# A change to a kernel

A Trainium2 kernel in raw Bass. Each change is traced through the code before it is run; then its result is given, and at the end why.

## The inputs

From the reference program:

~~~python
kernel_name = 'mk_seq_postln_d1_jaxref_r4_e8eba2'
~~~

The reference program's inputs, by name, type and shape:

~~~text
L0_attn_x: float32 [1, 4096, 512]
L0_attn_Wq: float32 [512, 512]
L0_attn_Wk: float32 [512, 512]
L0_attn_Wv: float32 [512, 512]
L0_attn_Wg: float32 [512, 512]
L0_attn_Wp: float32 [512, 512]
L0_ffn_W_up: float32 [2048, 512]
L0_ffn_W_gate: float32 [2048, 512]
L0_ffn_W_down: float32 [512, 2048]
~~~

## The kernel

This version passes the check below. Parts that the changes do not touch are left out, as marked.

~~~python
from contextlib import ExitStack
import numpy as np
import concourse.bass as bass
import concourse.mybir as mybir
from concourse.alu_op_type import AluOpType as ALU
ACT = mybir.ActivationFunctionType
AX = mybir.AxisListType
F32 = mybir.dt.float32
F32R = mybir.dt.float32r
F16 = mybir.dt.float16
I32 = mybir.dt.int32
P = 128
TOKENS, D, E = 4096, 512, 2048
KT = D // P
ET = E // P
CHUNKS = TOKENS // P
UNROLL = 4
BLOCK = 512
BLOCKS = TOKENS // BLOCK
TT = BLOCK // P
PIECE = 1024
MATS = 3
PIECES = MATS * D * E // (P * PIECE)
PER_MAT = PIECES // MATS
PER_STEP = PIECES // UNROLL
ROW_SCALE = 64.0
W_SCALE = 256.0
H_SCALE = 8.0
RMS_EPS = float(np.finfo(np.float32).eps)
LN_EPS = 1e-5
QUANT_EPS = 1e-8
EXPONENT_BITS = 0x7F800000
K_, Q_, G_, V_, OUT_ = range(5)
def at(i, p):
    i = i + p // UNROLL
    p = p % UNROLL
    return i * UNROLL + p, i * 2 + p // 2, i, p
def build(nc, x, w_attn, w_ffn, out):
    ctx = ExitStack()
    phase_a = ExitStack()
    def sem(name):
        return ctx.enter_context(nc.semaphore(name))
    def sb(name, shape, dt, where=ctx):
        return where.enter_context(nc.sbuf_tensor(name, shape, dt))
    y_dram = nc.dram_tensor("y_dram", (CHUNKS, P, D), F32, kind="Internal").ap()
    yh_dram = nc.dram_tensor("yh_dram", (CHUNKS, P, D), F16, kind="Internal").ap()
    yl_dram = nc.dram_tensor("yl_dram", (CHUNKS, P, D), F16, kind="Internal").ap()
    codes = sb("codes", [P, MATS * ET, D], F16)
# ... lines 49 to 60 left out
    w_proj = sb("w_proj", [P, 4, 2, KT, D], F16, phase_a)
    w_out = [sb(f"w_out_{n}", [P, KT, D], F32R, phase_a) for n in ("hi", "lo")]
    stage = sb("stage", [P, 4, PIECE], F32, phase_a)
    below = sb("below", [P, PIECE], F16, phase_a)
    kv = [sb(f"kv_{n}", [P, KT, D], F32R, phase_a) for n in ("hi", "lo")]
# ... lines 66 to 73 left out
    kT = [sb(f"kT_{n}", [P, KT, P], F32R, phase_a) for n in ("hi", "lo")]
    kN = [sb(f"kN_{n}", [P, D], F32R, phase_a) for n in ("hi", "lo")]
    vN = [sb(f"vN_{n}", [P, D], F32R, phase_a) for n in ("hi", "lo")]
    s_cross = sb("s_cross", [P, P], F32, phase_a)
    s_sum = sb("s_sum", [P, P], F32, phase_a)
    sT32 = sb("sT32", [P, P], F32, phase_a)
    sT = [sb(f"sT_{n}", [P, P], F32R, phase_a) for n in ("hi", "lo")]
    gate_t = sb("gate_t", [P, D], F32, phase_a)
    og32 = sb("og32", [P, D], F32, phase_a)
    ogT = [sb(f"ogT_{n}", [P, KT, P], F32R, phase_a) for n in ("hi", "lo")]
    u32 = sb("u32", [P, D], F32, phase_a)
    y32 = sb("y32", [P, D], F32, phase_a)
    yhl = sb("yhl", [P, 2, D], F16, phase_a)
    squares = sb("squares", [P, D], F16, phase_a)
    junk = sb("junk", [P, PIECE], F16, phase_a)
    causal = sb("causal", [P, P], F32, phase_a)
    ident = sb("ident", [P, P], F32, phase_a)
    wmax = sb("wmax", [P, 4], F32, phase_a)
    wmax_all = sb("wmax_all", [P, 4], F32, phase_a)
    wpow = sb("wpow", [P, 4], F32, phase_a)
    winv = sb("winv", [P, 4], F32, phase_a)
    wscale = sb("wscale", [P, 4], F32, phase_a)
    wunscale = sb("wunscale", [P, 4], F32, phase_a)
    msum = sb("msum", [P, 4], F32, phase_a)
    msum_all = sb("msum_all", [P, 4], F32, phase_a)
    ssq = sb("ssq", [P, 2], F32, phase_a)
    rms = sb("rms", [P, 2], F32, phase_a)
    phase_a.close()
    def raw_weight(n):
        return codes[:, 8 * n:8 * n + 8, :].bitcast(F32).rearrange("p a b -> p (a b)")
    res = [sb(f"res{b}", [P, TT, D], F32) for b in range(2)]
    silu_u = sb("silu_u", [P, 2, BLOCK], F32)
    h32 = sb("h32", [P, BLOCK], F32)
    hT = [sb(f"hT_{n}", [P, 2, BLOCK], F16) for n in ("hi", "lo")]
    state = [ctx.enter_context(nc.psum_tensor(f"state{t}", [P, D], F32)) for t in range(4)]
    work = [ctx.enter_context(nc.psum_tensor(f"work{t}", [P, D], F32)) for t in range(4)]
    USES = 10
    TQ, TK, PK, SC, PQ, OO, TOG, PG, WP, PV = range(USES)
    def bank(p, use):
        return work[(USES * p + use) % 4]
    def bank_of(p, end):
        return (lambda use: state[{TQ: 0, TK: 1, SC: 2, OO: 3, TOG: 0, WP: 1}[use]]) if end else (lambda use: bank(p, use))
    consts_ready = sem("consts_ready")
    passed = sem("passed")
    fill_done = sem("fill_done")
    w_loaded = [sem(f"w_loaded{n}") for n in range(5)]
    wmax_ready, wmax_all_ready = sem("wmax_ready"), sem("wmax_all_ready")
    small = sem("small")
    whi_ready, wlo_ready, w_out_ready = sem("whi_ready"), sem("wlo_ready"), sem("w_out_ready")
    piece_loaded = [sem(f"piece_loaded{s}") for s in range(4)]
    abs_done, msum_ready, msum_all_ready, thr_ready = (sem(n) for n in ("abs_done", "msum_ready", "msum_all_ready", "thr_ready"))
    below_ready, piece_coded = sem("below_ready"), sem("piece_coded")
    x_loaded = [sem(f"x_loaded{s}") for s in range(UNROLL)]
    ssq_ready, ms_ready, rms_ready = sem("ssq_ready"), sem("ms_ready"), sem("rms_ready")
    xhi_ready, xlo_ready = sem("xhi_ready"), sem("xlo_ready")
    xT_loaded = [sem(f"xT_loaded{s}") for s in range(2)]
    pk_done, pq_done, pg_done, pv_done = (sem(n) for n in ("pk_done", "pq_done", "pg_done", "pv_done"))
    k_ready, q_ready, g_ready, v_ready = (sem(n) for n in ("k_ready", "q_ready", "g_ready", "v_ready"))
    tq_done, tk_done, tog_done = (sem(n) for n in ("tq_done", "tk_done", "tog_done"))
# ... lines 133 to 138 left out
        sem(n) for n in ("s_done", "s_crossed", "s_summed", "s_masked", "shi_ready", "slo_ready"))
# ... lines 140 to 150 left out
        sem(n) for n in ("z_read", "stats2_ready", "mv2_ready", "vareps2_ready", "rstd2_ready"))
    out_ready = sem("out_ready")
    out_stored = [sem(f"out_stored{b}") for b in range(2)]
    block = ctx.enter_context(nc.Block())
    def carry(engine):
        engine.sem_inc(passed, 1)
    @block.sync
    def _(sp):
        def load_weight(n):
            sp.dma_start(raw_weight(n), w_attn[n]).then_inc(w_loaded[n], 16)
        def load_x(i, p):
            c, _, _, slot = at(i, p)
            sp.dma_start(x32[:, slot, :], x[c]).then_inc(x_loaded[slot], 16)
        def load_piece(t, slot):
            sp.dma_start(stage[:, slot, :], w_ffn[t]).then_inc(piece_loaded[slot], 16)
        def transpose_x(i, p):
            c, _, _, slot = at(i, p)
            sp.wait_ge(xhi_ready, c + 1)
            carry(sp)
            sp.dma_start(xnT[:, slot % 2, 0], xn[:, 0, :], transpose=True).then_inc(xT_loaded[slot % 2], 16)
            sp.wait_ge(xlo_ready, c + 1)
            carry(sp)
            sp.dma_start(xnT[:, slot % 2, 1], xn[:, 1, :], transpose=True).then_inc(xT_loaded[slot % 2], 16)
        def store_y(i, p):
            c, _, _, _ = at(i, p)
            sp.wait_ge(y_ready, c + 1)
            carry(sp)
            sp.dma_start(y_dram[c], y32[:]).then_inc(y_stored, 16)
            sp.wait_ge(yhi_ready, c + 1)
            carry(sp)
            sp.dma_start(yh_dram[c], yhl[:, 0, :]).then_inc(y_stored, 16)
            sp.wait_ge(ylo_ready, c + 1)
            carry(sp)
            sp.dma_start(yl_dram[c], yhl[:, 1, :]).then_inc(y_stored, 16)
        def load_transposed(b, slot):
            for part, src in enumerate((yh_dram, yl_dram)):
                sp.dma_start(yT[slot][:, part], src[bass.ts(b, TT)].rearrange("t p d -> (t p) d"),
                             transpose=True).then_inc(yT_loaded[slot], 16)
        def load_rows(b, slot):
            sp.dma_start(res[slot][:], y_dram[bass.ts(b, TT)].rearrange("t p d -> p t d")).then_inc(res_loaded[slot], 16)
        def store_block(b, slot):
            sp.wait_ge(out_ready, TT * (b + 1))
            carry(sp)
            sp.dma_start(out[bass.ts(b, TT)].rearrange("t p d -> p t d"), res[slot][:]).then_inc(out_stored[slot], 16)
        def step(i, p, first=False, summing=False, coding=False, last=False):
            c, _, _, _ = at(i, p)
            if summing:
                for t in range(PER_STEP * p, PER_STEP * (p + 1)):
                    if t >= 4:
                        sp.wait_ge(abs_done, t - 3)
                    load_piece(t, t % 4)
            if coding:
                if p == 0:
                    sp.wait_ge(abs_done, PIECES)
                sp.wait_ge(piece_coded, c - UNROLL + 1)
                carry(sp)
                load_piece(c - UNROLL, p)
            if last and p == 1:
                sp.wait_ge(y_stored, 48 * (CHUNKS - UNROLL))
                load_transposed(0, 0)
                load_transposed(1, 1)
            if not first:
                store_y(i, p - 1)
            if not (last and p >= 2):
                sp.wait_ge(pv_done, c + 1)
                carry(sp)
                transpose_x(i, p + 2)
            if not last:
                sp.wait_ge(u_ready, c + 1)
                carry(sp)
                load_x(i, p + UNROLL)
        load_x(0, 0)
        load_weight(K_)
        load_weight(Q_)
        load_x(0, 1)
        transpose_x(0, 0)
        load_weight(G_)
        load_weight(V_)
        load_weight(OUT_)
        load_x(0, 2)
        load_x(0, 3)
        transpose_x(0, 1)
        for p in range(UNROLL):
            step(0, p, first=p == 0, summing=True)
        with sp.Fori(1, CHUNKS // UNROLL - 1) as i:
            for p in range(UNROLL):
                step(i, p, coding=True)
        for p in range(UNROLL):
            step(CHUNKS // UNROLL - 1, p, last=True)
        store_y(CHUNKS // UNROLL - 1, UNROLL - 1)
        sp.wait_ge(y_stored, 48 * CHUNKS)
# ... lines 242 to 254 left out
            sp.dma_start(out[TT * (BLOCKS - 1) + tt], res[1][:, tt, :]).then_inc(out_stored[1], 16)
        sp.wait_ge(out_stored[0], 16 * (BLOCKS // 2))
        sp.wait_ge(out_stored[1], 16 * (BLOCKS // 2 - 1 + TT))
    @block.tensor
    def _(pe):
        PARTS = ((0, 0), (0, 1), (1, 0))
        def project(i, p, which, use, done):
            _, _, _, slot = at(i, p)
            dst = bank(p - 1, use)
            for k in range(KT):
                for n, (a, b) in enumerate(PARTS):
                    mm = pe.matmul(dst[:], xnT[:, slot % 2, a, k, :], w_proj[:, which, b, k, :],
                                   start=n == 0 and k == 0, stop=n == 2 and k == KT - 1)
            mm.then_inc(done, 1)
        def transposes(dst, src, done):
            for k in range(KT):
                mm = pe.transpose(dst[:, k * P:(k + 1) * P], src[:, k * P:(k + 1) * P], ident[:])
            mm.then_inc(done, 1)
        def split_product(dst, lhs, rhs, start, stop):
            for n, (a, b) in enumerate(PARTS):
                mm = pe.matmul(dst, lhs[a], rhs[b], start=start and n == 0, stop=stop and n == 2, skip_group_check=True)
            return mm
        def tiles(t, n):
            return [t[0][:, n, :], t[1][:, n, :]]
        def step(i, p, first=False, last=False):
            c, _, _, _ = at(i, p)
            end = last and p == UNROLL - 1
# ... lines 282 to 313 left out
            if end:
                pe.wait_ge(ogTlo_ready, c)
                pe.wait_ge(piece_coded, UNROLL + PIECES)
                expand(0, 0, 0, GATE)
            else:
# ... lines 319 to 330 left out
            else:
                pe.wait_ge(kNlo_ready, c + 1)
                for t in range(KT):
                    split_product(state[t][:], [part[:, t * P:(t + 1) * P] for part in kN], [vN[0][:], vN[1][:]],
                                  first, True).then_inc(state_done, 1)
                pe.wait_ge(k_ready, c + 2)
            pe.wait_ge(og_ready, c + 1)
# ... lines 338 to 350 left out
            if not end:
                project(i, p + 1, V_, PV, pv_done)
        UP, GATE = 0, 1
        def expand(b, slot, t, which):
            dst, done = (work[t % 2], up_done) if which == UP else (work[2 + t % 2], gate_done)
            for k in range(KT):
                for part in range(2):
                    mm = pe.matmul(dst[:], codes[:, which * ET + t, k * P:(k + 1) * P], yT[slot][:, part, k, :],
                                   start=part == 0 and k == 0, stop=part == 1 and k == KT - 1)
            mm.then_inc(done, 1)
        pe.wait_ge(consts_ready, 3)
        pe.wait_ge(xT_loaded[0], 32)
        for n, (which, use, done) in enumerate(((K_, PK, pk_done), (Q_, PQ, pq_done), (G_, PG, pg_done), (V_, PV, pv_done))):
            pe.wait_ge(wlo_ready, n + 1)
            project(0, 0, which, use, done)
        for p in range(UNROLL):
            step(0, p, first=p == 0)
        with pe.Fori(1, CHUNKS // UNROLL - 1) as i:
            for p in range(UNROLL):
                step(i, p)
        for p in range(UNROLL):
            step(CHUNKS // UNROLL - 1, p, last=True)
        def contract(b, t):
            pe.wait_ge(hlo_ready, b * ET + t + 1)
            for tt in range(TT):
                if t == 0:
                    pe.wait_ge(z_read, TT * b + tt + 1)
                for part in range(2):
                    mm = pe.matmul(state[tt][:], hT[part][:, t % 2, tt * P:(tt + 1) * P], codes[:, 2 * ET + t, :],
                                   start=t == 0 and part == 0, stop=t == ET - 1 and part == 1, skip_group_check=True)
                mm.then_inc(down_done, 1)
        def ffn_block(b, b2, slot, last=False):
            for t in range(ET):
                ahead = (t + 2) % ET
                if not (last and ahead < 2):
                    nb, nslot = (b, slot) if t < ET - 2 else (b + 1, 1 - slot)
                    if t == ET - 2:
                        pe.wait_ge(yT_loaded[1 - slot], 32 * (b2 + slot + 1))
                    pe.wait_ge(h_ready, nb * ET + ahead + 1)
                    expand(nb, nslot, ahead, UP)
                    expand(nb, nslot, ahead, GATE)
                contract(b, t)
# ... lines 393 to 399 left out
    def _(act):
        def square_x(i, p):
            c, _, c4, slot = at(i, p)
            act.wait_ge(x_loaded[slot], 16 * (c4 + 1))
            act.wait_ge(ssq_ready, c)
            act.activation(squares[:], x32[:, slot, :], ACT.Square, accum_out=ssq[:, slot % 2:slot % 2 + 1]).then_inc(ssq_ready, 1)
        def norm_x(i, p):
            c, c2, _, slot = at(i, p)
            act.wait_ge(rms_ready, c + 1)
            if not (isinstance(c, int) and c == 0):
                pc, pc2, _, pslot = at(i, p - 1)
                act.wait_ge(xT_loaded[pslot % 2], 32 * (pc2 + 1))
            act.activation(xn[:, 0, :], x32[:, slot, :], ACT.Copy, scale=rms[:, slot % 2:slot % 2 + 1]).then_inc(xhi_ready, 1)
        def project_k(c, p):
            act.wait_ge(pk_done, c + 1)
            act.wait_ge(kNlo_ready, c)
            act.activation(k32[:], bank(p - 1, PK)[:], ACT.Silu, scale=wunscale[:, K_:K_ + 1]).then_inc(k_ready, 1)
        def project_q(c, p):
            act.wait_ge(pq_done, c + 1)
            act.activation(q32[:], bank(p - 1, PQ)[:], ACT.Silu, scale=wunscale[:, Q_:Q_ + 1]).then_inc(q_ready, 1)
        def project_g(c, p):
            act.wait_ge(pg_done, c + 1)
            act.wait_ge(og_ready, c)
            act.activation(gate_t[:], bank(p - 1, PG)[:], ACT.Tanh, scale=wunscale[:, G_:G_ + 1]).then_inc(g_ready, 1)
        def project_v(c, p):
            act.wait_ge(pv_done, c + 1)
            act.wait_ge(vNlo_ready, c)
            act.activation(v32[:], bank(p - 1, PV)[:], ACT.Silu, scale=wunscale[:, V_:V_ + 1]).then_inc(v_ready, 1)
        def sum_pieces(p, third):
            n = PER_STEP // 3
            for t in range(PER_STEP * p + n * third, PER_STEP * p + n * (third + 1)):
                act.wait_ge(piece_loaded[t % 4], 16 * (t // 4 + 1))
                act.wait_ge(abs_done, t)
                act.activation(junk[:], stage[:, t % 4, :], ACT.Abs, accum_out=asum[:, t:t + 1]).then_inc(abs_done, 1)
        def step(i, p, summing=False, last=False):
            c, _, _, _ = at(i, p)
            nxt = not (last and p == UNROLL - 1)
            my = bank_of(p, not nxt)
            act.wait_ge(tq_done, c + 1)
            act.activation(qT[0], my(TQ)[:].rearrange("p (k t) -> p k t", k=KT), ACT.Copy).then_inc(qThi_ready, 1)
            act.wait_ge(tk_done, c + 1)
            act.activation(kT[0][:], my(TK)[:].rearrange("p (k t) -> p k t", k=KT), ACT.Copy).then_inc(kThi_ready, 1)
            if not (last and p >= 2):
                square_x(i, p + 2)
            if summing:
                sum_pieces(p, 0)
            if nxt:
                project_k(c + 1, p + 1)
            if not (last and p >= 2):
                norm_x(i, p + 2)
            if nxt:
                project_q(c + 1, p + 1)
            if summing:
                sum_pieces(p, 1)
            act.wait_ge(tog_done, c + 1)
            act.activation(ogT[0][:], my(TOG)[:].rearrange("p (k t) -> p k t", k=KT), ACT.Copy).then_inc(ogThi_ready, 1)
            if nxt:
                for t in range(KT):
                    act.wait_ge(state_done, KT * c + t + 1)
                    act.activation(kv[0][:, t, :], state[t][:], ACT.Copy).then_inc(kvhi_ready, 1)
                project_g(c + 1, p + 1)
                if summing:
                    sum_pieces(p, 2)
                project_v(c + 1, p + 1)
        def split_weight(n):
            src = raw_weight(n)
            act.wait_ge(w_loaded[n], 16)
            if n < OUT_:
                act.wait_ge(small, 5 * (n + 1))
                act.activation(w_proj[:, n, 0].rearrange("p k d -> p (k d)"), src, ACT.Copy,
                               scale=wscale[:, n:n + 1]).then_inc(whi_ready, 1)
            else:
                act.activation(w_out[0][:].rearrange("p k d -> p (k d)"), src, ACT.Copy).then_inc(whi_ready, 1)
        square_x(0, 0)
        norm_x(0, 0)
        square_x(0, 1)
        split_weight(K_)
        split_weight(Q_)
        norm_x(0, 1)
        project_k(0, 0)
        split_weight(G_)
        project_q(0, 0)
        split_weight(V_)
        project_g(0, 0)
        split_weight(OUT_)
        project_v(0, 0)
        for p in range(UNROLL):
            step(0, p, summing=True)
        with act.Fori(1, CHUNKS // UNROLL - 1) as i:
            for p in range(UNROLL):
                step(i, p)
        for p in range(UNROLL):
            step(CHUNKS // UNROLL - 1, p, last=True)
        act.wait_ge(small, 30)
        def tile(b, t):
            n = b * ET + t
            act.wait_ge(up_done, n + 1)
            act.wait_ge(h_ready, n + 1)
            act.activation(silu_u[:, t % 2, :], work[t % 2][:], ACT.Silu, scale=ffn_scale[:, 0:1]).then_inc(silu_ready, 1)
            act.wait_ge(h_ready, n + 3)
            if not (isinstance(n, int) and n < 2):
                act.wait_ge(down_done, TT * (n - 1))
            act.activation(hT[0][:, t % 2, :], h32[:], ACT.Copy).then_inc(hhi_ready, 1)
        for t in range(ET):
            tile(0, t)
        with act.Fori(1, BLOCKS) as b:
            for t in range(ET):
                tile(b, t)
    @block.vector
    def _(dve):
        def small_done(n):
            dve.wait_ge(small, n)
        def largest_weight(n):
            dve.wait_ge(w_loaded[n], 16)
            dve.tensor_reduce(wmax[:, n:n + 1], raw_weight(n), AX.X, ALU.max, apply_absolute_value=True).then_inc(wmax_ready, 1)
        def scale_of_weight(n):
            col = slice(n, n + 1)
            dve.wait_ge(wmax_all_ready, n + 1)
            dve.tensor_scalar(wmax_all[:, col], wmax_all[:, col], 2.0 ** -100, None, ALU.max).then_inc(small, 1)
            small_done(5 * n + 1)
            dve.tensor_scalar(wpow[:, col].bitcast(I32), wmax_all[:, col].bitcast(I32), EXPONENT_BITS, None,
                              ALU.bitwise_and).then_inc(small, 1)
            small_done(5 * n + 2)
            dve.reciprocal(winv[:, col], wpow[:, col]).then_inc(small, 1)
            small_done(5 * n + 3)
            dve.tensor_scalar(wscale[:, col], winv[:, col], W_SCALE, None, ALU.mult).then_inc(small, 1)
            dve.tensor_scalar(wunscale[:, col], wpow[:, col], (0.5 if n == G_ else 1.0) / (W_SCALE * ROW_SCALE), None,
                              ALU.mult).then_inc(small, 1)
        def split_weight(n):
            dve.wait_ge(whi_ready, n + 1)
            dve.scalar_tensor_tensor(out=w_proj[:, n, 1].rearrange("p k d -> p (k d)"), in0=raw_weight(n),
                                     scalar=wscale[:, n:n + 1], in1=w_proj[:, n, 0].rearrange("p k d -> p (k d)"),
                                     op0=ALU.mult, op1=ALU.subtract).then_inc(wlo_ready, 1)
        def norm_x(i, p):
            c, _, _, slot = at(i, p)
            dve.wait_ge(xhi_ready, c + 1)
            dve.scalar_tensor_tensor(out=xn[:, 1, :], in0=x32[:, slot, :], scalar=rms[:, slot % 2:slot % 2 + 1],
                                     in1=xn[:, 0, :], op0=ALU.mult, op1=ALU.subtract).then_inc(xlo_ready, 1)
        def split_k(c):
            dve.wait_ge(k_ready, c + 1)
            dve.tensor_copy(kN[0][:], k32[:]).then_inc(kNhi_ready, 1)
            dve.wait_ge(kNhi_ready, c + 1)
            dve.tensor_tensor(kN[1][:], k32[:], kN[0][:].bitcast(F32), ALU.subtract).then_inc(kNlo_ready, 1)
        def split_v(c):
            dve.wait_ge(v_ready, c + 1)
            dve.tensor_copy(vN[0][:], v32[:]).then_inc(vNhi_ready, 1)
            dve.wait_ge(vNhi_ready, c + 1)
            dve.tensor_tensor(vN[1][:], v32[:], vN[0][:].bitcast(F32), ALU.subtract).then_inc(vNlo_ready, 1)
        def low_of(dst, src, hi, hi_ready, value, done):
            dve.wait_ge(hi_ready, value)
            dve.tensor_tensor(dst, src, hi.bitcast(F32), ALU.subtract).then_inc(done, 1)
        def store_norm(i, p):
            c, _, _, _ = at(i, p)
            dve.wait_ge(rstd_ready, c + 1)
            dve.wait_ge(y_stored, 48 * c)
            dve.tensor_scalar(y32[:], u32[:], ln[:, 0, 0:1], rstd[:, 0:1], ALU.subtract, ALU.mult).then_inc(y_ready, 1)
            dve.wait_ge(y_ready, c + 1)
            dve.tensor_scalar(yhl[:, 0, :], y32[:], ROW_SCALE, None, ALU.mult).then_inc(yhi_ready, 1)
            dve.wait_ge(yhi_ready, c + 1)
            dve.scalar_tensor_tensor(out=yhl[:, 1, :], in0=y32[:], scalar=ROW_SCALE, in1=yhl[:, 0, :],
                                     op0=ALU.mult, op1=ALU.subtract).then_inc(ylo_ready, 1)
        def tile(b, t):
            n = b * ET + t
            dve.wait_ge(silu_ready, n + 1)
            dve.wait_ge(gate_done, n + 1)
            dve.wait_ge(hlo_ready, n)
            dve.scalar_tensor_tensor(out=h32[:], in0=silu_u[:, t % 2, :], scalar=ffn_scale[:, 3:4], in1=work[2 + t % 2][:],
                                     op0=ALU.mult, op1=ALU.mult).then_inc(h_ready, 1)
            dve.wait_ge(hhi_ready, n + 1)
            dve.tensor_tensor(hT[1][:, t % 2, :], h32[:], hT[0][:, t % 2, :], ALU.subtract).then_inc(hlo_ready, 1)
        def step(i, p, first=False, coding=False, last=False):
            c, _, _, _ = at(i, p)
            nxt = not (last and p == UNROLL - 1)
            my = bank_of(p, not nxt)
            low_of(qT[1], my(TQ)[:].rearrange("p (k t) -> p k t", k=KT), qT[0], qThi_ready, c + 1, qTlo_ready)
            low_of(kT[1][:], my(TK)[:].rearrange("p (k t) -> p k t", k=KT), kT[0][:], kThi_ready, c + 1, kTlo_ready)
            dve.wait_ge(s_done, c + 1)
            dve.tensor_copy(s_cross[:], my(SC)[:, P:2 * P]).then_inc(s_crossed, 1)
            dve.wait_ge(s_crossed, c + 1)
            dve.tensor_tensor(s_sum[:], my(SC)[:, 0:P], s_cross[:], ALU.add).then_inc(s_summed, 1)
            dve.wait_ge(s_summed, c + 1)
            dve.tensor_tensor(sT32[:], s_sum[:], causal[:], ALU.mult).then_inc(s_masked, 1)
            dve.wait_ge(s_masked, c + 1)
            dve.tensor_copy(sT[0][:], sT32[:]).then_inc(shi_ready, 1)
            dve.wait_ge(shi_ready, c + 1)
            dve.tensor_tensor(sT[1][:], sT32[:], sT[0][:].bitcast(F32), ALU.subtract).then_inc(slo_ready, 1)
            if not first:
                store_norm(i, p - 1)
            if coding:
                dve.wait_ge(piece_loaded[p], 16 * (PER_STEP + i))
                if p == 0:
                    dve.wait_ge(thr_ready, 1)
                dve.wait_ge(piece_coded, c)
                piece = c - UNROLL
                dve.tensor_scalar(below[:], stage[:, p, :], nthr[:, bass.ts(piece, 1)], None, ALU.is_lt).then_inc(below_ready, 1)
                dve.wait_ge(below_ready, piece + 1)
                dve.scalar_tensor_tensor(out=codes[:, bass.ts(piece, 2), :].rearrange("p a b -> p (a b)"),
                                         in0=stage[:, p, :], scalar=thr[:, bass.ts(piece, 1)], in1=below[:],
                                         op0=ALU.is_gt, op1=ALU.subtract).then_inc(piece_coded, 1)
            if not (last and p >= 2):
                norm_x(i, p + 2)
            dve.wait_ge(o_done, c + 1)
            dve.scalar_tensor_tensor(out=og32[:], in0=gate_t[:], scalar=1.0, in1=my(OO)[:],
                                     op0=ALU.add, op1=ALU.mult).then_inc(og_ready, 1)
            low_of(ogT[1][:], my(TOG)[:].rearrange("p (k t) -> p k t", k=KT), ogT[0][:], ogThi_ready, c + 1, ogTlo_ready)
            if nxt:
                for t in range(KT):
                    low_of(kv[1][:, t, :], state[t][:], kv[0][:, t, :], kvhi_ready, KT * c + t + 1, kvlo_ready)
                split_k(c + 1)
            if not nxt:
                tile(0, 0)
            dve.wait_ge(wp_done, c + 1)
            dve.scalar_tensor_tensor(out=u32[:], in0=my(WP)[:], scalar=0.5, in1=x32[:, p % UNROLL, :],
                                     op0=ALU.mult, op1=ALU.add).then_inc(u_ready, 1)
            dve.wait_ge(u_ready, c + 1)
            dve.bn_stats(stats[:], u32[:]).then_inc(stats_ready, 1)
            dve.wait_ge(stats_ready, c + 1)
            carry(dve)
            dve.bn_aggr(ln[:, 0, :], stats[:]).then_inc(mv_ready, 1)
            if nxt:
                split_v(c + 1)
        def thresholds():
            dve.wait_ge(abs_done, PIECES)
            dve.tensor_reduce(msum[:, 0:MATS], asum[:].rearrange("p (m j) -> p m j", m=MATS), AX.X, ALU.add).then_inc(msum_ready, 1)
            dve.wait_ge(msum_all_ready, 1)
            dve.tensor_scalar(ffn_scale[:, 0:MATS], msum_all[:, 0:MATS], 1.0 / (D * E), QUANT_EPS, ALU.mult, ALU.add).then_inc(small, 1)
            small_done(21)
            for m in range(MATS):
                dve.tensor_scalar(nthr[:, m * PER_MAT:(m + 1) * PER_MAT], minus_half[:], ffn_scale[:, m:m + 1], None,
                                  ALU.mult).then_inc(small, 1)
            small_done(24)
            dve.tensor_scalar(thr[:], nthr[:], -1.0, None, ALU.mult).then_inc(thr_ready, 1)
            dve.reciprocal(ffn_scale[:, 5:6], ffn_scale[:, 0:1]).then_inc(small, 1)
            dve.tensor_tensor(ffn_scale[:, 6:7], ffn_scale[:, 0:1], ffn_scale[:, 1:2], ALU.mult).then_inc(small, 1)
            small_done(26)
            dve.tensor_scalar(ffn_scale[:, 3:4], ffn_scale[:, 5:6], 1.0 / (H_SCALE * ROW_SCALE), None, ALU.mult).then_inc(small, 1)
            dve.tensor_tensor(ffn_scale[:, 7:8], ffn_scale[:, 6:7], ffn_scale[:, 2:3], ALU.mult).then_inc(small, 1)
            small_done(28)
            dve.tensor_scalar(ffn_scale[:, 4:5], ffn_scale[:, 7:8], H_SCALE, None, ALU.mult).then_inc(small, 1)
            dve.tensor_scalar(ffn_scale[:, 0:1], ffn_scale[:, 0:1], 1.0 / ROW_SCALE, None, ALU.mult).then_inc(small, 1)
        dve.sem_inc(z_read, TT)
        dve.sem_inc(h_ready, 2)
        dve.sem_inc(piece_coded, UNROLL)
        dve.memset(minus_half[:], -0.5).then_inc(consts_ready, 1)
        largest_weight(K_)
        norm_x(0, 0)
        scale_of_weight(K_)
        largest_weight(Q_)
        split_weight(K_)
        scale_of_weight(Q_)
        largest_weight(G_)
        split_weight(Q_)
        norm_x(0, 1)
        scale_of_weight(G_)
        largest_weight(V_)
        split_weight(G_)
        scale_of_weight(V_)
        split_k(0)
        split_weight(V_)
        split_v(0)
        dve.wait_ge(consts_ready, 3)
        for p in range(UNROLL):
            step(0, p, first=p == 0)
        thresholds()
        with dve.Fori(1, CHUNKS // UNROLL - 1) as i:
            for p in range(UNROLL):
                step(i, p, coding=True)
        for p in range(UNROLL):
            step(CHUNKS // UNROLL - 1, p, last=True)
        def residual(b, b2, slot):
            dve.wait_ge(res_loaded[slot], 16 * (b2 + 1))
            for tt in range(TT):
                dve.wait_ge(down_done, TT * (ET * b + ET - 1) + tt + 1)
                dve.scalar_tensor_tensor(out=res[slot][:, tt, :], in0=state[tt][:], scalar=ffn_scale[:, 4:5],
                                         in1=res[slot][:, tt, :], op0=ALU.mult, op1=ALU.add).then_inc(z_read, 1)
        def norm_stats(b, slot, tts):
            for tt in tts:
                dve.wait_ge(z_read, TT * (b + 1) + tt + 1)
                dve.bn_stats(stats2[:, tt, :], res[slot][:, tt, :]).then_inc(stats2_ready, 1)
        def norm_moments(b):
            for tt in range(TT):
                dve.wait_ge(stats2_ready, TT * b + tt + 1)
                carry(dve)
                bn = dve.bn_aggr(ln2[:, tt, :], stats2[:, tt, :])
            bn.then_inc(mv2_ready, 1)
        def norm_out(b, slot, tts):
            dve.wait_ge(rstd2_ready, b + 1)
            for tt in tts:
                dve.tensor_scalar(res[slot][:, tt, :], res[slot][:, tt, :], ln2[:, tt, 0:1], rstd2[:, tt:tt + 1],
                                  ALU.subtract, ALU.mult).then_inc(out_ready, 1)
        HALVES = (range(TT // 2), range(TT // 2, TT))
        def ffn_block(b, b2, slot, first=False):
            for t in range(ET):
                if not (first and t == 0):
# ... lines 694 to 705 left out
        ffn_block(0, 0, 0, first=True)
# ... lines 707 to 715 left out
    def _(pool):
        pool.memset(causal[:], 1.0).then_inc(fill_done, 1)
        pool.memset(ident[:], 0.0).then_inc(fill_done, 1)
        pool.wait_ge(fill_done, 2)
        pool.affine_select(out=causal[:], in_=causal[:], compare_op=ALU.is_ge, fill=0.0, base=0, pattern=[[1, P]],
                           channel_multiplier=-1).then_inc(consts_ready, 1)
        pool.affine_select(out=ident[:], in_=ident[:], compare_op=ALU.not_equal, fill=1.0, base=0, pattern=[[1, P]],
                           channel_multiplier=-1).then_inc(consts_ready, 1)
        pool.wait_ge(consts_ready, 3)
        def rms_of(i, p):
            c, _, _, slot = at(i, p)
            col = slice(slot % 2, slot % 2 + 1)
            pool.wait_ge(ssq_ready, c + 1)
            carry(pool)
            s2 = ROW_SCALE * ROW_SCALE
            pool.tensor_scalar(ssq[:, col], ssq[:, col], 1.0 / (D * s2), RMS_EPS / s2, ALU.mult, ALU.add).then_inc(ms_ready, 1)
            pool.wait_ge(ms_ready, c + 1)
            pool.tensor_tensor(rms[:, col], ssq[:, col], minus_half[:, 0:1], ALU.pow).then_inc(rms_ready, 1)
        def weight_max(n):
            pool.wait_ge(wmax_ready, n + 1)
            pool.partition_all_reduce(wmax_all[:, n:n + 1], wmax[:, n:n + 1], P, bass.bass_isa.ReduceOp.max).then_inc(wmax_all_ready, 1)
        def rstd_of(c):
            pool.wait_ge(mv_ready, c + 1)
            carry(pool)
            pool.tensor_scalar(ln[:, 0, 1:2], ln[:, 0, 1:2], LN_EPS, None, ALU.add).then_inc(vareps_ready, 1)
            pool.wait_ge(vareps_ready, c + 1)
            pool.tensor_tensor(rstd[:, 0:1], ln[:, 0, 1:2], minus_half[:, 0:1], ALU.pow).then_inc(rstd_ready, 1)
        def step(i, p, last=False):
            c, _, _, _ = at(i, p)
            if not (last and p >= 2):
                rms_of(i, p + 2)
            rstd_of(c)
        rms_of(0, 0)
        weight_max(K_)
        rms_of(0, 1)
        weight_max(Q_)
        weight_max(G_)
        weight_max(V_)
        pool.wait_ge(whi_ready, OUT_ + 1)
        pool.tensor_tensor(w_out[1][:].rearrange("p k d -> p (k d)"), raw_weight(OUT_),
                           w_out[0][:].bitcast(F32).rearrange("p k d -> p (k d)"), ALU.subtract).then_inc(w_out_ready, 1)
        for p in range(UNROLL):
            step(0, p)
        pool.wait_ge(msum_ready, 1)
        pool.partition_all_reduce(msum_all[:, 0:MATS], msum[:, 0:MATS], P, bass.bass_isa.ReduceOp.add).then_inc(msum_all_ready, 1)
        with pool.Fori(1, CHUNKS // UNROLL - 1) as i:
            for p in range(UNROLL):
                step(i, p)
        for p in range(UNROLL):
            step(CHUNKS // UNROLL - 1, p, last=True)
        with pool.Fori(0, BLOCKS) as b:
            pool.wait_ge(mv2_ready, b + 1)
            carry(pool)
            pool.tensor_scalar(ln2[:, :, 1:2], ln2[:, :, 1:2], LN_EPS, None, ALU.add).then_inc(vareps2_ready, 1)
            pool.wait_ge(vareps2_ready, b + 1)
            pool.tensor_tensor(rstd2[:], ln2[:, :, 1], minus_half[:, 0:TT], ALU.pow).then_inc(rstd2_ready, 1)
    ctx.close()
def kernel(**inputs):
# ... lines 774 to 776 left out
    def contraction_first(w):
        o, i = w.shape
        return w.T.reshape(i // P, P, o).transpose(1, 0, 2)
    w_attn = np.stack([contraction_first(f[f"L0_attn_W{n}"]).reshape(P, KT * D) for n in "kqgvp"])
# ... lines 781 to 789 left out
    args = [nc.dram_tensor(n, a.shape, mybir.dt.from_np(a.dtype), kind="ExternalInput").ap() for n, a in arrays.items()]
    out = nc.dram_tensor("out", (CHUNKS, P, D), F32, kind="ExternalOutput").ap()
# ... lines 792 to 795 left out
~~~

## The check

Each version is built for the chip and then run in the instruction-level simulator with its race detector on. The run must end, and the outputs must be finite and agree with the reference within bounds. A version can fail by a data race, a semaphore race, a deadlock, NaN or inf, wrong values, a read of memory that it has not written, or a refusal by the build. The simulator fills memory that was never written with NaN and refuses most reads of bytes that still belong to an earlier tile.

## Change 1, to the kernel above

~~~diff
--- before.py
+++ after.py
@@ -22,7 +22,10 @@
 MATS = 3
 PIECES = MATS * D * E // (P * PIECE)
 PER_MAT = PIECES // MATS
-PER_STEP = PIECES // UNROLL
+SUM_GROUPS = (4, 2, 2)
+PER_STEP = sum(SUM_GROUPS)
+SUM_STEPS = PIECES // PER_STEP
+HALF = KT * D // 2
 ROW_SCALE = 64.0
 W_SCALE = 256.0
 H_SCALE = 8.0
@@ -88,6 +91,7 @@
     junk = sb("junk", [P, PIECE], F16, phase_a)
     causal = sb("causal", [P, P], F32, phase_a)
     ident = sb("ident", [P, P], F32, phase_a)
+    wmax_part = sb("wmax_part", [P, 4, 3], F32, phase_a)
     wmax = sb("wmax", [P, 4], F32, phase_a)
     wmax_all = sb("wmax_all", [P, 4], F32, phase_a)
     wpow = sb("wpow", [P, 4], F32, phase_a)
@@ -99,8 +103,11 @@
     ssq = sb("ssq", [P, 2], F32, phase_a)
     rms = sb("rms", [P, 2], F32, phase_a)
     phase_a.close()
-    def raw_weight(n):
-        return codes[:, 8 * n:8 * n + 8, :].bitcast(F32).rearrange("p a b -> p (a b)")
+    def raw_weight(n, half=None):
+        lo, hi = (8 * n, 8 * n + 8) if half is None else (8 * n + 4 * half, 8 * n + 4 * half + 4)
+        return codes[:, lo:hi, :].bitcast(F32).rearrange("p a b -> p (a b)")
+    def proj_half(n, part, half):
+        return w_proj[:, n, part, KT // 2 * half:KT // 2 * (half + 1), :].rearrange("p k d -> p (k d)")
     res = [sb(f"res{b}", [P, TT, D], F32) for b in range(2)]
     silu_u = sb("silu_u", [P, 2, BLOCK], F32)
     h32 = sb("h32", [P, BLOCK], F32)
@@ -117,7 +124,7 @@
     passed = sem("passed")
     fill_done = sem("fill_done")
     w_loaded = [sem(f"w_loaded{n}") for n in range(5)]
-    wmax_ready, wmax_all_ready = sem("wmax_ready"), sem("wmax_all_ready")
+    wmax_part_ready, wmax_ready, wmax_all_ready = sem("wmax_part_ready"), sem("wmax_ready"), sem("wmax_all_ready")
     small = sem("small")
     whi_ready, wlo_ready, w_out_ready = sem("whi_ready"), sem("wlo_ready"), sem("w_out_ready")
     piece_loaded = [sem(f"piece_loaded{s}") for s in range(4)]
@@ -157,7 +164,8 @@
     @block.sync
     def _(sp):
         def load_weight(n):
-            sp.dma_start(raw_weight(n), w_attn[n]).then_inc(w_loaded[n], 16)
+            for half in range(2):
+                sp.dma_start(raw_weight(n, half), w_attn[n][:, HALF * half:HALF * (half + 1)]).then_inc(w_loaded[n], 16)
         def load_x(i, p):
             c, _, _, slot = at(i, p)
             sp.dma_start(x32[:, slot, :], x[c]).then_inc(x_loaded[slot], 16)
@@ -221,8 +229,8 @@
                 load_x(i, p + UNROLL)
         load_x(0, 0)
         load_weight(K_)
+        load_x(0, 1)
         load_weight(Q_)
-        load_x(0, 1)
         transpose_x(0, 0)
         load_weight(G_)
         load_weight(V_)
@@ -231,7 +239,7 @@
         load_x(0, 3)
         transpose_x(0, 1)
         for p in range(UNROLL):
-            step(0, p, first=p == 0, summing=True)
+            step(0, p, first=p == 0, summing=p < SUM_STEPS)
         with sp.Fori(1, CHUNKS // UNROLL - 1) as i:
             for p in range(UNROLL):
                 step(i, p, coding=True)
@@ -258,10 +266,12 @@
     @block.tensor
     def _(pe):
         PARTS = ((0, 0), (0, 1), (1, 0))
-        def project(i, p, which, use, done):
+        def project(i, p, which, use, done, first=False):
             _, _, _, slot = at(i, p)
             dst = bank(p - 1, use)
             for k in range(KT):
+                if first and k % (KT // 2) == 0:
+                    pe.wait_ge(wlo_ready, 2 * which + 1 + k // (KT // 2))
                 for n, (a, b) in enumerate(PARTS):
                     mm = pe.matmul(dst[:], xnT[:, slot % 2, a, k, :], w_proj[:, which, b, k, :],
                                    start=n == 0 and k == 0, stop=n == 2 and k == KT - 1)
@@ -360,9 +370,8 @@
             mm.then_inc(done, 1)
         pe.wait_ge(consts_ready, 3)
         pe.wait_ge(xT_loaded[0], 32)
-        for n, (which, use, done) in enumerate(((K_, PK, pk_done), (Q_, PQ, pq_done), (G_, PG, pg_done), (V_, PV, pv_done))):
-            pe.wait_ge(wlo_ready, n + 1)
-            project(0, 0, which, use, done)
+        for which, use, done in ((K_, PK, pk_done), (Q_, PQ, pq_done), (G_, PG, pg_done), (V_, PV, pv_done)):
+            project(0, 0, which, use, done, first=True)
         for p in range(UNROLL):
             step(0, p, first=p == 0)
         with pe.Fori(1, CHUNKS // UNROLL - 1) as i:
@@ -425,9 +434,9 @@
             act.wait_ge(pv_done, c + 1)
             act.wait_ge(vNlo_ready, c)
             act.activation(v32[:], bank(p - 1, PV)[:], ACT.Silu, scale=wunscale[:, V_:V_ + 1]).then_inc(v_ready, 1)
-        def sum_pieces(p, third):
-            n = PER_STEP // 3
-            for t in range(PER_STEP * p + n * third, PER_STEP * p + n * (third + 1)):
+        def sum_pieces(p, group):
+            start = PER_STEP * p + sum(SUM_GROUPS[:group])
+            for t in range(start, start + SUM_GROUPS[group]):
                 act.wait_ge(piece_loaded[t % 4], 16 * (t // 4 + 1))
                 act.wait_ge(abs_done, t)
                 act.activation(junk[:], stage[:, t % 4, :], ACT.Abs, accum_out=asum[:, t:t + 1]).then_inc(abs_done, 1)
@@ -462,14 +471,14 @@
                     sum_pieces(p, 2)
                 project_v(c + 1, p + 1)
         def split_weight(n):
-            src = raw_weight(n)
-            act.wait_ge(w_loaded[n], 16)
+            act.wait_ge(w_loaded[n], 32)
             if n < OUT_:
-                act.wait_ge(small, 5 * (n + 1))
-                act.activation(w_proj[:, n, 0].rearrange("p k d -> p (k d)"), src, ACT.Copy,
-                               scale=wscale[:, n:n + 1]).then_inc(whi_ready, 1)
+                act.wait_ge(small, 4 * n + 3)
+                for half in range(2):
+                    act.activation(proj_half(n, 0, half), raw_weight(n, half), ACT.Copy,
+                                   scale=wscale[:, n:n + 1]).then_inc(whi_ready, 1)
             else:
-                act.activation(w_out[0][:].rearrange("p k d -> p (k d)"), src, ACT.Copy).then_inc(whi_ready, 1)
+                act.activation(w_out[0][:].rearrange("p k d -> p (k d)"), raw_weight(n), ACT.Copy).then_inc(whi_ready, 1)
         square_x(0, 0)
         norm_x(0, 0)
         square_x(0, 1)
@@ -484,13 +493,13 @@
         split_weight(OUT_)
         project_v(0, 0)
         for p in range(UNROLL):
-            step(0, p, summing=True)
+            step(0, p, summing=p < SUM_STEPS)
         with act.Fori(1, CHUNKS // UNROLL - 1) as i:
             for p in range(UNROLL):
                 step(i, p)
         for p in range(UNROLL):
             step(CHUNKS // UNROLL - 1, p, last=True)
-        act.wait_ge(small, 30)
+        act.wait_ge(small, 26)
         def tile(b, t):
             n = b * ET + t
             act.wait_ge(up_done, n + 1)
@@ -509,27 +518,29 @@
     def _(dve):
         def small_done(n):
             dve.wait_ge(small, n)
-        def largest_weight(n):
-            dve.wait_ge(w_loaded[n], 16)
-            dve.tensor_reduce(wmax[:, n:n + 1], raw_weight(n), AX.X, ALU.max, apply_absolute_value=True).then_inc(wmax_ready, 1)
+        def largest_weight(n, half):
+            dve.wait_ge(w_loaded[n], 32 if half or n else 16)
+            dve.tensor_reduce(wmax_part[:, n, half:half + 1], raw_weight(n, half), AX.X, ALU.max,
+                              apply_absolute_value=True).then_inc(wmax_part_ready, 1)
+            if half:
+                dve.wait_ge(wmax_part_ready, 2 * n + 3)
+                dve.tensor_reduce(wmax[:, n:n + 1], wmax_part[:, n, :], AX.X, ALU.max).then_inc(wmax_ready, 1)
         def scale_of_weight(n):
             col = slice(n, n + 1)
             dve.wait_ge(wmax_all_ready, n + 1)
-            dve.tensor_scalar(wmax_all[:, col], wmax_all[:, col], 2.0 ** -100, None, ALU.max).then_inc(small, 1)
-            small_done(5 * n + 1)
             dve.tensor_scalar(wpow[:, col].bitcast(I32), wmax_all[:, col].bitcast(I32), EXPONENT_BITS, None,
                               ALU.bitwise_and).then_inc(small, 1)
-            small_done(5 * n + 2)
+            small_done(4 * n + 1)
             dve.reciprocal(winv[:, col], wpow[:, col]).then_inc(small, 1)
-            small_done(5 * n + 3)
+            small_done(4 * n + 2)
             dve.tensor_scalar(wscale[:, col], winv[:, col], W_SCALE, None, ALU.mult).then_inc(small, 1)
             dve.tensor_scalar(wunscale[:, col], wpow[:, col], (0.5 if n == G_ else 1.0) / (W_SCALE * ROW_SCALE), None,
                               ALU.mult).then_inc(small, 1)
         def split_weight(n):
-            dve.wait_ge(whi_ready, n + 1)
-            dve.scalar_tensor_tensor(out=w_proj[:, n, 1].rearrange("p k d -> p (k d)"), in0=raw_weight(n),
-                                     scalar=wscale[:, n:n + 1], in1=w_proj[:, n, 0].rearrange("p k d -> p (k d)"),
-                                     op0=ALU.mult, op1=ALU.subtract).then_inc(wlo_ready, 1)
+            for half in range(2):
+                dve.wait_ge(whi_ready, 2 * n + half + 1)
+                dve.scalar_tensor_tensor(out=proj_half(n, 1, half), in0=raw_weight(n, half), scalar=wscale[:, n:n + 1],
+                                         in1=proj_half(n, 0, half), op0=ALU.mult, op1=ALU.subtract).then_inc(wlo_ready, 1)
         def norm_x(i, p):
             c, _, _, slot = at(i, p)
             dve.wait_ge(xhi_ready, c + 1)
@@ -586,7 +597,7 @@
             if not first:
                 store_norm(i, p - 1)
             if coding:
-                dve.wait_ge(piece_loaded[p], 16 * (PER_STEP + i))
+                dve.wait_ge(piece_loaded[p], 16 * (PIECES // UNROLL + i))
                 if p == 0:
                     dve.wait_ge(thr_ready, 1)
                 dve.wait_ge(piece_coded, c)
@@ -618,40 +629,47 @@
             dve.bn_aggr(ln[:, 0, :], stats[:]).then_inc(mv_ready, 1)
             if nxt:
                 split_v(c + 1)
-        def thresholds():
+        def sum_of_weights():
             dve.wait_ge(abs_done, PIECES)
             dve.tensor_reduce(msum[:, 0:MATS], asum[:].rearrange("p (m j) -> p m j", m=MATS), AX.X, ALU.add).then_inc(msum_ready, 1)
+        def thresholds():
             dve.wait_ge(msum_all_ready, 1)
             dve.tensor_scalar(ffn_scale[:, 0:MATS], msum_all[:, 0:MATS], 1.0 / (D * E), QUANT_EPS, ALU.mult, ALU.add).then_inc(small, 1)
-            small_done(21)
+            small_done(17)
             for m in range(MATS):
                 dve.tensor_scalar(nthr[:, m * PER_MAT:(m + 1) * PER_MAT], minus_half[:], ffn_scale[:, m:m + 1], None,
                                   ALU.mult).then_inc(small, 1)
-            small_done(24)
+            small_done(20)
             dve.tensor_scalar(thr[:], nthr[:], -1.0, None, ALU.mult).then_inc(thr_ready, 1)
             dve.reciprocal(ffn_scale[:, 5:6], ffn_scale[:, 0:1]).then_inc(small, 1)
             dve.tensor_tensor(ffn_scale[:, 6:7], ffn_scale[:, 0:1], ffn_scale[:, 1:2], ALU.mult).then_inc(small, 1)
-            small_done(26)
+            small_done(22)
             dve.tensor_scalar(ffn_scale[:, 3:4], ffn_scale[:, 5:6], 1.0 / (H_SCALE * ROW_SCALE), None, ALU.mult).then_inc(small, 1)
             dve.tensor_tensor(ffn_scale[:, 7:8], ffn_scale[:, 6:7], ffn_scale[:, 2:3], ALU.mult).then_inc(small, 1)
-            small_done(28)
+            small_done(24)
             dve.tensor_scalar(ffn_scale[:, 4:5], ffn_scale[:, 7:8], H_SCALE, None, ALU.mult).then_inc(small, 1)
             dve.tensor_scalar(ffn_scale[:, 0:1], ffn_scale[:, 0:1], 1.0 / ROW_SCALE, None, ALU.mult).then_inc(small, 1)
         dve.sem_inc(z_read, TT)
         dve.sem_inc(h_ready, 2)
         dve.sem_inc(piece_coded, UNROLL)
         dve.memset(minus_half[:], -0.5).then_inc(consts_ready, 1)
-        largest_weight(K_)
+        dve.memset(wmax_part[:], 2.0 ** -100).then_inc(wmax_part_ready, 1)
+        dve.wait_ge(wmax_part_ready, 1)
+        largest_weight(K_, 0)
         norm_x(0, 0)
+        largest_weight(K_, 1)
         scale_of_weight(K_)
-        largest_weight(Q_)
+        largest_weight(Q_, 0)
+        largest_weight(Q_, 1)
         split_weight(K_)
         scale_of_weight(Q_)
-        largest_weight(G_)
+        largest_weight(G_, 0)
+        largest_weight(G_, 1)
         split_weight(Q_)
         norm_x(0, 1)
         scale_of_weight(G_)
-        largest_weight(V_)
+        largest_weight(V_, 0)
+        largest_weight(V_, 1)
         split_weight(G_)
         scale_of_weight(V_)
         split_k(0)
@@ -660,6 +678,8 @@
         dve.wait_ge(consts_ready, 3)
         for p in range(UNROLL):
             step(0, p, first=p == 0)
+            if p == SUM_STEPS - 1:
+                sum_of_weights()
         thresholds()
         with dve.Fori(1, CHUNKS // UNROLL - 1) as i:
             for p in range(UNROLL):
@@ -751,13 +771,14 @@
         weight_max(Q_)
         weight_max(G_)
         weight_max(V_)
-        pool.wait_ge(whi_ready, OUT_ + 1)
+        pool.wait_ge(whi_ready, 2 * OUT_ + 1)
         pool.tensor_tensor(w_out[1][:].rearrange("p k d -> p (k d)"), raw_weight(OUT_),
                            w_out[0][:].bitcast(F32).rearrange("p k d -> p (k d)"), ALU.subtract).then_inc(w_out_ready, 1)
         for p in range(UNROLL):
             step(0, p)
-        pool.wait_ge(msum_ready, 1)
-        pool.partition_all_reduce(msum_all[:, 0:MATS], msum[:, 0:MATS], P, bass.bass_isa.ReduceOp.add).then_inc(msum_all_ready, 1)
+            if p == SUM_STEPS - 1:
+                pool.wait_ge(msum_ready, 1)
+                pool.partition_all_reduce(msum_all[:, 0:MATS], msum[:, 0:MATS], P, bass.bass_isa.ReduceOp.add).then_inc(msum_all_ready, 1)
         with pool.Fori(1, CHUNKS // UNROLL - 1) as i:
             for p in range(UNROLL):
                 step(i, p)
~~~

### Trace

**Step 1. The hunks, in order.**
- Constants: `SUM_GROUPS = (4, 2, 2)`, `PER_STEP` 6 to 8, `SUM_STEPS` = 3, `HALF` = 1024.
- `wmax_part` [P,4,3] F32 is new. `raw_weight` takes a half, and `proj_half` is new.
- Semaphore `wmax_part_ready` is new.
- `load_weight`: two DMAs, each adding 16 to `w_loaded[n]`. `load_x(0, 1)` moves before weight Q.
- SP and ACT sum only while `p < SUM_STEPS`.
- `project(..., first=True)` waits on `wlo_ready` per half.
- ACT: `sum_pieces` by group; `split_weight` in halves, `small` at 4n+3; later `small` at 26.
- DVE: `largest_weight` per half, clamp dropped, `small` renumbered, `split_weight` in halves, coding wait rewritten, `sum_of_weights` split off, one memset added.
- Pool: `whi_ready` at 9; the `msum` reduction moves after step 2.

**Step 2. Shapes and bytes of the halves.** For n=1, half=1, `raw_weight` takes rows 12 to 15: 4×512 F16 values, or 1024 F32. The DRAM slice is 1024:2048 of 2048, so the shapes agree. `proj_half` takes k rows 2 and 3, also 1024 elements. Each half covers the same weights in all three places.

**Step 3. The maximum.** `memset(wmax_part[:], 2.0 ** -100)` raises `wmax_part_ready` to 1, and DVE waits for 1. K's halves raise it to 2 and 3, and the second reduce waits for 2·0+3 = 3. For V the halves give 8 and 9, and the wait is 9. Is column 2 ever unwritten? No: the memset fills it, and it now holds the floor that the removed `ALU.max` supplied. `wmax` is written before `wmax_ready` rises, and Pool waits for n+1.

**Step 4. `small`.** Each weight adds four: 4n+1 (`wpow`), 4n+2 (`winv`), 4n+3 (`wscale`), 4n+4 (`wunscale`). ACT now waits only for 4n+3. Does its later read of `wunscale` in `project_k(0, 0)` lose its order? It follows `pk_done`, whose matmuls wait for `wlo_ready` 1 and 2. DVE's split of K makes those increments after the `wunscale` op in the same queue. The Trainium skill (PSUM page) calls this queue strict FIFO and says that engine-attached updates fire on completion, so the split's increment also covers the earlier write. G, Q and V follow the same chain. After four weights the count is 16; thresholds go 17, 20, 22, 24, 26, matching every `small_done` and ACT's 26.

**Step 5. `whi_ready` and `wlo_ready`.** ACT adds two per weight, 8 in all, then 1 for OUT. Pool's `2 * OUT_ + 1` = 9 is met only after OUT's copy. DVE waits for 2n+half+1. PE waits at k=0 and k=2 for 2·which+1 and 2·which+2: 1 and 2 for K, 7 and 8 for V. The order K, Q, G, V agrees with `range(5)`.

**Step 6. Prologue cycle?** ACT's split of K needs `small` 3, which needs Pool's K maximum, `rms_of(0, 0)` and `largest_weight(K_, 1)`. DVE's `norm_x(0, 0)` before it needs `xhi_ready` 1, from ACT's `norm_x(0, 0)`, ahead of all splits. ACT's split of Q needs `small` 7, after DVE's split of K, which needs only ACT's K halves. ACT's `norm_x(0, 1)` needs Pool's `rms_of(0, 1)`, placed after K's maximum. No cycle appears.

**Step 7. Summing, by hand.** `PIECES` = 24, with 8 per step over p = 0, 1, 2.
- p=0: SP loads 0 to 7, and piece 7 waits for `abs_done` 4. ACT's first group is 0 to 3, before `project_k(1, 1)`, so SP gets through.
- p=1: piece 15 waits for 12, ACT's first group being 8 to 11. That group needs piece 11, whose load waits for 8, reached in step 0.
- p=2: piece 23 waits for 20, first group 16 to 19. ACT's `square_x(0, 4)` before it needs a load that SP issued in its step 0.

No wait points forward.

**Step 8. Coding slots.** Each slot gets 24/4 = 6 loads, then one per trip. DVE waits for 16·(6+i): 112 at i=1, the seventh load. Leaving `PER_STEP` there would have asked for a ninth; the hunk uses `PIECES // UNROLL`.

**Step 9. The moved reduction.** DVE's `sum_of_weights` follows step 2 and waits for `abs_done` 24, which ACT reaches before `project_v(3, 3)`. Pool waits for `msum_ready` 1 after its own step 2, whose `rstd_of(2)` DVE has already served. `thresholds` still waits for `msum_all_ready`. This closes.

**Step 10. The half loads.** SP issues both halves of K with nothing between:
`sp.dma_start(raw_weight(n, half), ...).then_inc(w_loaded[n], 16)`.
DVE then runs `dve.wait_ge(w_loaded[n], 32 if half or n else 16)`, so for K and half 0 the wait is 16 while the total in flight is 32. Does 16 mean that half 0 has landed? The Trainium skill's DMA page says it does not. Engines finish independently, completion is not FIFO per issuing engine, and two in-flight DMAs on one semaphore can fill each other's count. For instance, 10 increments from half 0 and 6 from half 1 make 16 with parts of half 0 missing. No intervening SP wait orders the second issue after the first completion. The following `tensor_reduce` reads `raw_weight(0, 0)` straight away, and the wait has no other guard. The question stays open: this wait can be met by different increments.

**Step 11. The other two-DMA semaphores.** `xT_loaded` is awaited at 32 per chunk, `y_stored` at multiples of 48 and `yT_loaded` at 32 per block, all full totals where printed. Q, G and V wait for 32 even on half 0, and so does ACT's `split_weight`. Only K's first reduce asks for a partial total.

**Step 12. Space and left-out lines.** `wmax_part` adds 48 bytes per partition before padding; the total cannot be formed from the printed lines. The phase B buffers take 26 KiB, inside the 32 KiB of `w_proj`, ahead of the new tensor, so their overlap is unchanged. Parts of `step`, `ffn_block` and `kernel` are left out and carry no weight here.

**Step 13. Forecast.** Counts, shapes and cycles close. What remains is the wait for 16 on `w_loaded[0]` with two unordered DMAs adding to it, present on every run as a structural fault near the start. The race detector should report it as a semaphore race. The unordered read of the first half is the same fault seen from the data side and ranks second. Values would probably be right if the DMAs happened to finish in order.

Verdict before the run: it fails with a semaphore race (chance of passing: 14 in 100).

### Result

The version failed with a semaphore race.

~~~text
SemaphoreRace: DVE (I-4669) waits for semaphore $103 w_loaded0 >= 16, which can be met by SP (I-53) (incremented it to 16) and also by SP (I-54) (incremented it to 32): on hardware the wait may pass after either.
~~~

## Trying a fix

Step 10 found this fault: the message's DVE wait is K's first-half `w_loaded0 >= 16`, and SP (I-53) and SP (I-54) are the two half loads, raising it to 16 and 32. A semaphore per half removes the ambiguity and keeps the early reduce.

~~~diff
--- before.py
+++ after.py
@@ -124,5 +124,5 @@
     passed = sem("passed")
     fill_done = sem("fill_done")
-    w_loaded = [sem(f"w_loaded{n}") for n in range(5)]
+    w_loaded = [[sem(f"w_loaded{n}_{half}") for half in range(2)] for n in range(5)]
     wmax_part_ready, wmax_ready, wmax_all_ready = sem("wmax_part_ready"), sem("wmax_ready"), sem("wmax_all_ready")
     small = sem("small")
@@ -166,5 +166,5 @@
         def load_weight(n):
             for half in range(2):
-                sp.dma_start(raw_weight(n, half), w_attn[n][:, HALF * half:HALF * (half + 1)]).then_inc(w_loaded[n], 16)
+                sp.dma_start(raw_weight(n, half), w_attn[n][:, HALF * half:HALF * (half + 1)]).then_inc(w_loaded[n][half], 16)
         def load_x(i, p):
             c, _, _, slot = at(i, p)
@@ -472,5 +472,6 @@
                 project_v(c + 1, p + 1)
         def split_weight(n):
-            act.wait_ge(w_loaded[n], 32)
+            for half in range(2):
+                act.wait_ge(w_loaded[n][half], 16)
             if n < OUT_:
                 act.wait_ge(small, 4 * n + 3)
@@ -520,5 +521,5 @@
             dve.wait_ge(small, n)
         def largest_weight(n, half):
-            dve.wait_ge(w_loaded[n], 32 if half or n else 16)
+            dve.wait_ge(w_loaded[n][half], 16)
             dve.tensor_reduce(wmax_part[:, n, half:half + 1], raw_weight(n, half), AX.X, ALU.max,
                               apply_absolute_value=True).then_inc(wmax_part_ready, 1)
~~~

Each half load now has its own semaphore, raised once to 16, so each DVE wait has one possible source; ACT waits for both halves before it reads either. Five semaphores are added and no bytes. The remaining risks are a left-out use of `w_loaded` or a second fault hidden by this early one, such as ACT's shortened `small` wait. Both look less likely than a pass. Chance of passing: 85 in 100.

The patched version passed the check.

The run confirms that a semaphore per half removes the race in the simulator; the patched version was not run on a chip. The patch cures the fault, and adds no wait between the loads. It costs five semaphores, and it also lets the first reduces of Q, G and V start on their own half, where the change waited for 32. Waiting for 32 at K's first reduce would also do, but gives up its early start.

## Why change 1 failed

The Trainium skill's DMA page gives the rule: each engine that a DMA uses adds its own increment, DMAs in flight are not ordered, and two that share a semaphore can fill each other's count. Before the change one DMA per weight fed the semaphore, so 16 was its whole total.

On a chip the reduce could take stale bytes into K's maximum and so into its scale (not run); the page reports stale partitions from such sharing.

The trace in hindsight. The forecast was right. Steps 10 and 13 decided it, and the message confirms them: a partial count on a semaphore fed by two DMAs in flight. Step 11's claim that "Only K's first reduce asks for a partial total" holds on the printed lines.

The recounts hold: `small` ends at 26, `whi_ready` at 9, `wmax_part_ready` at 9, and the first coding wait is 112. The failing run says nothing of the later counts and orders. The patched version keeps those lines and passed, which supports the summing order and the renumbered counts in the simulator only.

Step 4's point that the split's increment covers the earlier `wunscale` write is an inference from strict FIFO. The finding about the semaphore rested on no left-out line; step 12's placing of the phase B buffers inside `w_proj` assumes that no left-out line opens `phase_a` with another tensor.

To carry over. When one load is split into several DMAs so that a consumer can start on the first part, check every wait below the combined total: with the DMAs in flight together on one semaphore, such a count does not say which part has landed.
